# A change to a kernel

A Trainium2 kernel in raw Bass. Each change is traced through the code before it is run; then its result is given, and at the end why.

## The inputs

The reference program's inputs, by name, type and shape:

~~~text
x: float32 [8, 100, 256]
ctx_512: float32 [8, 1444, 64]
L0_xattn_Wq: float32 [256, 256]
L0_xattn_Wkv_expand: float32 [512, 64]
L0_xattn_Wout: float32 [256, 256]
L0_ffn_router_w: float32 [8, 256]
L0_ffn_gate_up_proj: float32 [8, 256, 1024]
L0_ffn_down_proj: float32 [8, 512, 256]
L0_ffn_shared_gate_w: float32 [256, 512]
L0_ffn_shared_up_w: float32 [256, 512]
L0_ffn_shared_down_w: float32 [512, 256]
L1_xattn_Wq: float32 [2048, 256]
L1_xattn_w_kc_q: float32 [16, 128, 192]
L1_xattn_w_kc_kv: float32 [16, 128, 64]
L1_xattn_W_qr: float32 [16, 192, 64]
L1_xattn_W_kr: float32 [16, 64, 64]
L1_xattn_Wo: float32 [256, 2048]
L1_ffn_w_gate: float32 [1024, 256]
L1_ffn_w_up: float32 [1024, 256]
L1_ffn_w_down: float32 [256, 1024]
L1_ffn_ln_weight: float32 [1024]
~~~

## The kernel

This version passes the check below. Parts that the changes do not touch are left out, as marked.

~~~python
from contextlib import ExitStack
import concourse.bass as bass
from concourse import mybir
F32 = mybir.dt.float32
F32R = mybir.dt.float32r
BF16 = mybir.dt.bfloat16
ALU = mybir.AluOpType
ACT = mybir.ActivationFunctionType
AX = mybir.AxisListType
B, S, D = 8, 100, 256
T = B * S
HT = T // 2
DC = D // 128
LC, CD = 1444, 64
NH, HD = 16, 16
HS = 32
HG = 4
NG = NH // HG
NE, FI = 8, 512
FM = FI // 128
QK, QB, RD = 128, 192, 64
KT = 12
KP = -(-LC // KT)
KL = LC - (KP - 1) * KT
GH = NH // 2
GQ = GH * S
MT = -(-NH * S // 128)
MN = 482
MSTART = (0, 481, 962)
F1 = 1024
FC = F1 // 128
SLOTS = NG * KT
LAG = 3
KEEP_AT, TURN_AT, SPREAD_AT = 3, 4, 5
X_SLOT = 0
KEY_SLOT = (7, 9, 11)
BIG_SLOT = (1, 4, 7, 10)
LAT_SLOT = (4, 7, 10, 12)
M_SLOT = (14, 18, 22, 24, 26, 28, 30, 32, 34, 36, 37, 39, 40)
MX_SLOT = 42
OUT_SLOT = 8
XQ_SLOT, GU_SLOT = 17, (19, 21)
SQ_SLOT, QH_SLOT = 22, (25, 27, 29, 31)
HQ_SLOT, DOWN_SLOT = 35, 38
X4_SLOT, H_NORM_SLOT = 12, 24
ROTATE_SLOT = (4, 5, 7, 8, 10, 11)
LN_EPS, RMS_EPS, Q_EPS, Q_MAX = 1e-5, 1e-6, 1e-5, 127.0
ROUND = 12582912.0
MASKED = -1e30
ITEMS = (NE + 1) * FM * 2
EBUF = 3
PT_BUF, PS_BUF = 3, 4
KV_BUF = 3
def key_rows(t):
    return KP if t < KL else KP - 1
def key_start(t):
    return t * KP if t <= KL else KL * KP + (t - KL) * (KP - 1)
def m_rows(i):
    return min(128, NH * S - 128 * i)
def max_bank(b, i):
    return 0 if b == 0 and i % 2 else 4
def build(nc, x, ctx_in, wq0, wkv0, wout0, router, gate_up, down, sh_gate, sh_up, sh_down,
          wq1, kcq, kckv, wqr, wkr, wo1, fg, fu, fd, lnw, rope_q, rope_kc, rope_ks, out):
    with ExitStack() as ctx:
        def sem(name):
            return ctx.enter_context(nc.semaphore(name))
        total = 212544
        slab_at = -(-nc.sbuf_base // 64) * 64
        ctx.enter_context(nc.sbuf_tensor("slab", [128, total // 4 + 16], F32))
        cursor = [0]
        def size_of(shape, dt):
            n = 2 if dt == BF16 else 4
            for d in shape[1:]:
                n *= d
            return -(-n // 32) * 32
        def place(name, shape, dt=F32):
            at = cursor[0]
            cursor[0] += size_of(shape, dt)
            assert cursor[0] <= total, (name, cursor[0])
            return nc.alloc_sbuf_tensor_at(name, shape, dt, offset=slab_at + at)
# ... lines 81 to 124 left out
        wo_n = place("wo_n", [128, DC, NH * QK])
        woT = [place(f"woT{i}", [QK, 2, D]) for i in range(2)]
        end_1 = cursor[0]
        cursor[0] = after_fixed
        wq1_n = place("wq1_n", [QK, NH, D])
        kcq_n = place("kcq_n", [QK, NH, QB])
        fw = place("fw", [128, 2 * F1])
        fq = [place(f"fq{i}", [128, 2 * F1], BF16) for i in range(3)]
        end_2 = cursor[0]
        cursor[0] = after_fixed
        kv = [place(f"kv{i}", [KP, KT, 2 * CD + 1], F32R) for i in range(KV_BUF)]
        craw = [place(f"craw{i}", [KP, KT, CD]) for i in range(2)]
        ropekc = place("ropekc", [KP, KT, CD])
        ropeks = place("ropeks", [KP, KT, CD])
        kcos = place("kcos", [KP, 2, CD])
        ksin = place("ksin", [KP, 2, CD])
        kraw = place("kraw", [KP, 2, CD])
        ctu = place("ctu", [128, GQ])
        ct = place("ct", [128, GQ])
        lnw_b = place("lnw_b", [S, F1])
        sums = [place(f"sums{i}", [CD + 1, HT]) for i in range(2)]
        y = [place(f"y{i}", [S, D]) for i in range(2)]
        end_3 = cursor[0]
        after_stage = max(end_1, end_2, end_3)
        cursor[0] = after_stage
        xnT = place("xnT", [128, DC, T])
        xn = place("xn", [S, B, D])
        wqT = place("wqT", [128, DC, NG, 128])
# ... lines 153 to 165 left out
        cursor[0] = turned_once
# ... lines 167 to 171 left out
        cursor[0] = turned_once
        oT = place("oT", [128, DC, S])
        ao = place("ao", [S, D])
        cursor[0] = after_stage + size_of([128, DC, T], F32)
# ... lines 176 to 182 left out
        cursor[0] = after_stage + 3 * size_of([128, DC, T], F32)
        yT = place("yT", [128, DC, T])
        cursor[0] = after_stage
# ... lines 186 to 205 left out
        ps = ctx.enter_context(nc.psum_tensor("ps", [128, 8, 512], F32))
# ... lines 207 to 211 left out
        tails_set = sem("tails_set")
        ld_rk, ld_lnw = sem("ld_rk"), sem("ld_lnw")
# ... lines 214 to 220 left out
        qb_product, qb_kept_a, qb_kept_v = sem("qb_product"), sem("qb_kept_a"), sem("qb_kept_v")
# ... lines 222 to 233 left out
            sem("sc_turned"), sem("sc_kept"), sem("sc_spread"), sem("sc_spread_kept"))
        xr_ready, gu_done, silu_done, h_ready, down_done = (
            sem("xr_ready"), sem("gu_done"), sem("silu_done"), sem("h_ready"), sem("down_done"))
        y_kept_a, y_kept_v, y_turned, x2_ready = sem("y_kept_a"), sem("y_kept_v"), sem("y_turned"), sem("x2_ready")
        var3_ready, rstd3_ready, xn3_ready, x3_turned, x3_kept = (
            sem("var3_ready"), sem("rstd3_ready"), sem("xn3_ready"), sem("x3_turned"), sem("x3_kept"))
        craw_clear, kv_ready, k_turned, k_kept = (
            sem("craw_clear"), sem("kv_ready"), sem("k_turned"), sem("k_kept"))
        qbig_done, rope_done, q_done, q_hi, q_lo = (
            sem("qbig_done"), sem("rope_done"), sem("q_done"), sem("q_hi"), sem("q_lo"))
        m_done, m_reduced, m_turned, m_kept = sem("m_done"), sem("m_reduced"), sem("m_turned"), sem("m_kept")
        max_row = [sem(f"max_row{i}") for i in range(2)]
        s_done, ph_ready, pl_ready, pv_done = (
            sem("s_done"), sem("ph_ready"), sem("pl_ready"), sem("pv_done"))
# ... lines 248 to 257 left out
        SET_UP = 7 + NE
        ST1 = 16
        block = ctx.enter_context(nc.Block())
        def load_expert(sp, e):
            g, d, s = egu[e % EBUF], edn[e % EBUF], ld_e[e % EBUF]
            if e == 0:
                sp.dma_start(g[:, :, 0:FI], sh_gate.rearrange("(c p) n -> p c n", p=128)).then_inc(s, 16)
                sp.dma_start(g[:, :, FI:2 * FI], sh_up.rearrange("(c p) n -> p c n", p=128)).then_inc(s, 16)
                sp.dma_start(d[:, :, :], sh_down.rearrange("(m p) n -> p m n", p=128)).then_inc(s, 16)
            else:
                sp.dma_start(g[:, :, :], gate_up[e - 1].rearrange("(c p) n -> p c n", p=128)).then_inc(s, 16)
                sp.dma_start(d[:, :, :], down[e - 1].rearrange("(m p) n -> p m n", p=128)).then_inc(s, 16)
        def load_ternary(sp, i):
            if i:
                sp.wait_ge(w_scaled, i)
            dst = fw[:, :].rearrange("p (r n) -> p r n", r=2 if i == 2 else FC)
            sp.dma_start(dst, (fg, fu, fd)[i].rearrange("(r p) n -> p r n", p=128)).then_inc(ld_f[i], 16)
        def expert_loaded(e):
            return 32 * (e // EBUF + 1) + (16 if e % EBUF == 0 else 0)
        def load_keys(sp, b):
            if b >= 2:
                sp.wait_ge(kv_ready, KT // 2 * (b - 1))
            c = craw[b % 2]
            sp.dma_start(c[0:KP - 1, :, :], ctx_in[b, 0:(KP - 1) * KT, :].rearrange("(p t) d -> p t d", t=KT)).then_inc(ld_craw[b % 2], 16)
            sp.dma_start(c[KP - 1:KP, 0:KL, :], ctx_in[b, (KP - 1) * KT:LC, :].rearrange("(p t) d -> p t d", t=KL)).then_inc(ld_craw[b % 2], 16)
        def store_y(sp, b):
            sp.wait_ge(y_ready, b + 1)
            sp.dma_start(out[b], y[b % 2][:, :]).then_inc(y_stored[b % 2], 16)
        @block.sync
        def _(sp):
# ... lines 288 to 303 left out
            sp.wait_ge(out0_done, B)
            sp.wait_ge(o0_kept, B)
            sp.wait_ge(x1_ready, B)
            sp.wait_ge(xn2_turned, B)
            for e in range(EBUF):
                load_expert(sp, e)
            load_ternary(sp, 1)
            for e in range(EBUF, NE + 1):
                sp.wait_ge(down_done, 2 * FM * (e - EBUF + 1))
                load_expert(sp, e)
                if e == 5:
                    load_ternary(sp, 2)
            sp.wait_ge(qb_product, NH)
            sp.wait_ge(fq_turned, 6)
            sp.dma_start(ropekc[0:KP - 1, :, :], rope_kc[0:(KP - 1) * KT, :].rearrange("(p t) d -> p t d", t=KT)).then_inc(ld_rk, 16)
            sp.dma_start(ropeks[0:KP - 1, :, :], rope_ks[0:(KP - 1) * KT, :].rearrange("(p t) d -> p t d", t=KT)).then_inc(ld_rk, 16)
            sp.dma_start(lnw_b[:, :], lnw.rearrange("(a n) -> a n", a=1).to_broadcast([S, F1])).then_inc(ld_lnw, 16)
            sp.wait_ge(craw_clear, 2)
            sp.dma_start(ropekc[KP - 1:KP, 0:KL, :], rope_kc[(KP - 1) * KT:LC, :].rearrange("(p t) d -> p t d", t=KL)).then_inc(ld_rk, 16)
            sp.dma_start(ropeks[KP - 1:KP, 0:KL, :], rope_ks[(KP - 1) * KT:LC, :].rearrange("(p t) d -> p t d", t=KL)).then_inc(ld_rk, 16)
            load_keys(sp, 0)
            load_keys(sp, 1)
            for b in range(B):
                sp.wait_ge(m_kept, b + 1)
                if b >= 2:
                    sp.wait_ge(s_done, SLOTS * (b - 1))
                row = ql[b % 2][CD:CD + 1, :].bitcast(F32)
                for i0, n in ((0, MT - 1), (MT - 1, 1)):
                    w = m_rows(i0)
                    sp.dma_start(row[:, 128 * i0:128 * i0 + n * w].rearrange("a (i q) -> a i q", q=w),
# ... lines 334 to 340 left out
            for i in range(2):
                sp.wait_ge(y_stored[i], 16 * B // 2)
        def rotate_keys(pool, step, b, j):
            c, k = craw[b % 2], kv[b % KV_BUF]
            h = CD // 2
            r, t = slice(0, key_rows(2 * j)), slice(2 * j, 2 * j + 2)
            if j == 0:
                pool.wait_ge(ld_craw[b % 2], 32 * (b // 2 + 1))
                if b >= KV_BUF:
                    pool.wait_ge(pv_done, SLOTS * (b - KV_BUF + 1))
            nc.gpsimd.tensor_tensor(kcos[r, :, :], c[r, t, :], ropekc[r, t, :], ALU.mult)
            nc.gpsimd.tensor_tensor(ksin[r, :, 0:h], c[r, t, h:CD], ropeks[r, t, 0:h], ALU.mult)
            step(nc.gpsimd.tensor_tensor(ksin[r, :, h:CD], c[r, t, 0:h], ropeks[r, t, h:CD], ALU.mult))
            step(nc.gpsimd.tensor_tensor(kraw[r, :, :], kcos[r, :, :], ksin[r, :, :], ALU.add))
            step(nc.gpsimd.tensor_copy(k[r, t, CD:2 * CD], kraw[r, :, :]))
            nc.gpsimd.tensor_tensor(k[r, t, 0:CD], kraw[r, :, :], k[r, t, CD:2 * CD].bitcast(F32), ALU.subtract)\
                .then_inc(kv_ready, 1)
            pool.wait_ge(kv_ready, KT // 2 * b + j + 1)
        def norm_x4(pool, power, b):
            pool.wait_ge(var4_ready, b + 1)
            power(rstd4[:, :], veps4[:, :], S).then_inc(rstd4_ready, 1)
        def norm_h(pool, power, b):
            pool.wait_ge(varh_ready, b + 1)
            power(rstdh[:, :], vh[:, :], S).then_inc(rstdh_ready, 1)
        @block.gpsimd
        def _(pool):
            steps = [0]
            def step(ins):
                steps[0] += 1
                ins.then_inc(pool_step, 1)
                pool.wait_ge(pool_step, steps[0])
            def power(dst, src, rows):
                return nc.gpsimd.tensor_tensor(dst, src, mhalf[0:rows, 0:src.shape[1]], ALU.pow)
            step(nc.gpsimd.memset(ident[:, :], 0.0))
            step(nc.gpsimd.affine_select(out=ident[:, :], in_=ident[:, :], compare_op=ALU.not_equal, fill=1.0,
                                         base=0, pattern=[[-1, 128]], channel_multiplier=1))
            nc.gpsimd.tensor_copy(ident_bf[:, :], ident[:, :]).then_inc(set_up, 1)
            nc.gpsimd.memset(mhalf[:, :], -0.5).then_inc(set_up, 1)
            nc.gpsimd.memset(ones[:, :], 1.0).then_inc(set_up, 1)
            nc.gpsimd.memset(wqT[:, :, :, :], 0.0).then_inc(set_up, 1)
            nc.gpsimd.memset(wkT[:, :, :], 0.0).then_inc(set_up, 1)
            nc.gpsimd.memset(vaug[:, :, :, HD:HD + 1], 1.0).then_inc(set_up, 1)
            for e in range(NE):
                nc.gpsimd.memset(order[:, e:e + 1], float(NE - e)).then_inc(set_up, 1)
            step(nc.gpsimd.memset(mask[:, :], 0.0))
            nc.gpsimd.affine_select(out=mask[:, :], in_=mask[:, :], compare_op=ALU.is_ge, fill=MASKED,
# ... lines 387 to 390 left out
            for i in range(B + 2):
                if i < B:
                    pool.wait_ge(s0_max, i + 1)
                    nc.gpsimd.tensor_tensor(sm[i % 2][:, :, :], sm[i % 2][:, :, :],
                                            mx0[i % 2][:, :].unsqueeze(2).to_broadcast([S, NH, S]),
                                            ALU.subtract).then_inc(s0_shifted, 1)
                if i >= 2:
                    b = i - 2
                    pool.wait_ge(var2_ready, b + 1)
                    power(rstd[:, b:b + 1], veps[:, b:b + 1], S).then_inc(rstd2_ready, 1)
            for i in range(3):
                pool.wait_ge(w_abs, i + 1)
                nc.gpsimd.partition_all_reduce(wsum[:, i:i + 1], wcol[:, i:i + 1], 128,
                                               bass.bass_isa.ReduceOp.add).then_inc(w_mean, 1)
                pool.wait_ge(w_quant, 2 * i + 1)
                step(nc.gpsimd.tensor_scalar(fw[:, :], fw[:, :], winv[:, i:i + 1], 1.0, ALU.mult, ALU.min))
                step(nc.gpsimd.tensor_scalar(fw[:, :], fw[:, :], -1.0, ROUND, ALU.max, ALU.add))
                nc.gpsimd.tensor_scalar(fq[i][:, :], fw[:, :], ROUND, None, ALU.subtract).then_inc(w_scaled, 1)
                pool.wait_ge(w_scaled, i + 1)
                pool.wait_ge(w_quant, 2 * i + 2)
            pool.wait_ge(var3_ready, 1)
            power(rstd[:, :], veps[:, :], S).then_inc(rstd3_ready, 1)
            pool.wait_ge(qb_product, NH)
            pool.wait_ge(fq_turned, 6)
            pool.wait_ge(ld_rk, 32)
            for i in range(KV_BUF):
                step(nc.gpsimd.memset(kv[i][:, :, 2 * CD:2 * CD + 1].bitcast(F32), 1.0))
            for i in range(2):
                nc.gpsimd.memset(craw[i][:, :, :], 0.0).then_inc(craw_clear, 1)
                step(nc.gpsimd.memset(nmx[i][:, :], 0.0))
                nc.gpsimd.memset(kh1[i][CD:CD + 1, :].bitcast(F32), 1.0).then_inc(tails_set, 1)
                pool.wait_ge(tails_set, i + 1)
            pool.wait_ge(ld_rk, 64)
            for b in range(2):
                for j in range(KT // 2):
                    rotate_keys(pool, step, b, j)
            for b in range(B):
                for s in range(SLOTS):
                    k = SLOTS * b + s
                    pool.wait_ge(ph_ready, k + 1)
                    if k >= PS_BUF:
                        pool.wait_ge(pv_done, k - PS_BUF + 1)
                    r = slice(0, key_rows(k % KT))
                    nc.gpsimd.tensor_tensor(pl[k % PS_BUF][r, :], pt[k % PT_BUF][r, :], ph[k % PS_BUF][r, :].bitcast(F32),
                                            ALU.subtract).then_inc(pl_ready, 1)
                    if b and s == X4_SLOT:
# ... lines 437 to 447 left out
        def _(pe):
            mm, turn = nc.tensor.matmul, nc.tensor.transpose
            def job_bank(n):
                if n >= 4:
                    pe.wait_ge(w_kept, n - 3)
                return ps[:, 4 + n % 4, :]
# ... lines 454 to 487 left out
            def proj_bank():
                if job >= 4:
                    pe.wait_ge(proj_kept_v if job % 2 else proj_kept_a, (job - 4) // 2 + 1)
                return ps[:, job % 4, :]
            for n in range(2):
# ... lines 493 to 512 left out
            def stage_turn(i):
                pe.wait_ge(st_kept, i + 1 if i < 2 else i - 1 + 2)
                o = ps[:, 4 + i % 2, :]
                if i < 8:
# ... lines 517 to 550 left out
            for step in range(B + 3):
# ... lines 552 to 582 left out
                if 2 <= step <= B + 1:
                    b = step - 2
                    pe.wait_ge(ao_ready, b + 1)
                    if b:
                        pe.wait_ge(xn2_kept, b - 1) if b > 1 else None
                        pe.wait_ge(x1_ready, b)
                    for c in range(DC):
# ... lines 590 to 595 left out
                if step >= 3:
                    b = step - 3
                    pe.wait_ge(xn2_ready, b + 1)
                    pe.wait_ge(x1_ready, min(b + 2, B))
                    for c in range(DC):
                        last = turn(ps[:, 7, S * c:S * c + S], xn[:, b, 128 * c:128 * c + 128], ident[0:S, 0:S])
# ... lines 602 to 611 left out
            for h in range(NH):
                if h >= 4:
                    pe.wait_ge(qb_kept_v if h % 2 else qb_kept_a, (h - 4) // 2 + 1)
                for c in range(DC):
                    last = mm(ps[:, h % 4, QB * c:QB * c + QB], wq1_n[:, h, 128 * c:128 * c + 128], kcq_n[:, h, :],
                              start=True, stop=True)
                last.then_inc(qb_product, 1)
            pe.wait_ge(score_ready, 1)
            for b in range(B):
# ... lines 621 to 658 left out
            for b in range(B):
                if b >= 4:
                    pe.wait_ge(x2_ready, b - 3)
                for c in range(DC):
                    last = turn(ps[0:S, 4 + b % 4, 128 * c:128 * c + 128], yT[:, c, S * b:S * b + S], ident[:, :])
# ... lines 664 to 679 left out
            def turn_x3(b):
                pe.wait_ge(xn3_ready, b + 1)
                for c in range(DC):
                    last = turn(ps[:, 4, S * c:S * c + S], xn3[:, 128 * c:128 * c + 128], ident[0:S, 0:S])
                last.then_inc(x3_turned, 1)
            def q_big(b, g):
                if g == 0:
                    pe.wait_ge(x3_kept, b + 1)
                if NG * b + g:
                    pe.wait_ge(rope_done, NG * b + g)
                for i in range(HG):
                    h = HG * g + i
                    for c in range(DC):
                        mm(ps[:, 4, S * i:S * i + S], wqb[:, c, h, 0:128], x3T[:, c, :], start=c == 0, stop=c == DC - 1)
                for i in range(HG // 2):
                    h = HG * g + 2 * i
                    for c in range(DC):
                        last = mm(ps[:, 5, S * i:S * i + S], wqt[:, c, h:h + 2, :].rearrange("p h q -> p (h q)"),
                                  x3T[:, c, :], start=c == 0, stop=c == DC - 1)
                last.then_inc(qbig_done, 1)
            def q_latent(b, g):
                k = NG * b + g
                pe.wait_ge(rope_done, k + 1)
                if k:
                    pe.wait_ge(q_lo, k)
                if g == 2 and b >= 2:
                    pe.wait_ge(x3_ready, b - 1)
                for i in range(HG):
                    h = HG * g + i
                    for j in range(3):
                        last = mm(ps[0:CD, 6, S * i:S * i + S], amat[:, h, j, :],
                                  xyz[k % 2][:, j, i, :], start=j == 0, stop=j == 2)
                last.then_inc(q_done, 1)
            def turn_keys(b, j):
                pe.wait_ge(kv_ready, KT // 2 * b + 2 * j + 2)
                if 3 * b + j:
                    pe.wait_ge(k_kept, 3 * b + j)
                if j == 0 and b >= 2:
                    pe.wait_ge(c_ready, NG * (b - 1))
                for t in range(4 * j, 4 * j + 4):
                    at = key_start(t) - key_start(4 * j)
                    last = turn(ps[:, 7, at:at + key_rows(t)], kv[b % KV_BUF][0:key_rows(t), t, 0:2 * CD].bitcast(F32),
                                ident[0:key_rows(t), 0:key_rows(t)])
                last.then_inc(k_turned, 1)
            def max_tile(b, i):
                k = MT * b + i
                if i == 0:
                    pe.wait_ge(q_lo, NG * (b + 1))
                    pe.wait_ge(k_kept, 3 * (b + 1))
                behind = 2 if b == 0 and i else 1
                if k >= behind:
                    pe.wait_ge(m_reduced, k - behind + 1)
                w = m_rows(i)
                for n in range(3):
                    last = mm(ps[0:w, max_bank(b, i) + n, 0:MN], qh[b % 2][:, 128 * i:128 * i + w],
                              khl[b % 2][:, MSTART[n]:MSTART[n] + MN], start=True, stop=True)
                last.then_inc(m_done, 1)
            def turn_max(b):
                pe.wait_ge(tails_set, 2)
                pe.wait_ge(m_reduced, MT * (b + 1))
                turn(ps[0:MT, 6, 0:128], nmx[b % 2][:, :], ident[:, :]).then_inc(m_turned, 1)
            def scores(k):
                b, c, t = k // SLOTS, k // KT % NG, k % KT
                if k % SLOTS == 0:
                    pe.wait_ge(max_row[b % 2], 32 * (b // 2 + 1))
                if k >= 2:
                    pe.wait_ge(ph_ready, k - 1)
                keys = slice(key_start(t), key_start(t) + key_rows(t))
                for lhs, rhs, first in ((khl[b % 2], qh[b % 2], True), (kh1[b % 2], ql[b % 2], False)):
                    last = mm(ps[0:key_rows(t), k % 2, 0:HT], lhs[:, keys], rhs[:, HT * c:HT * c + HT],
                              start=first, stop=not first)
                last.then_inc(s_done, 1)
            def values(k):
                b, t, q = k // SLOTS, k % KT, k // KT
                pe.wait_ge(ph_ready, k + 1)
                if t == 0 and q >= 2:
                    pe.wait_ge(c_kept, q - 1)
                r, bank = slice(0, key_rows(t)), ps[:, 2 + q % 2, 0:HT]
                w, hi, lo = kv[b % KV_BUF], ph[k % PS_BUF], pl[k % PS_BUF]
                mm(bank[0:CD + 1, :], w[r, t, CD:2 * CD + 1], hi[r, :], start=t == 0, stop=False)
                mm(bank[0:CD, :], w[r, t, 0:CD], hi[r, :], start=False, stop=False)
                pe.wait_ge(pl_ready, k + 1)
                mm(bank[0:CD + 1, :], w[r, t, CD:2 * CD + 1], lo[r, :], start=False, stop=t == KT - 1).then_inc(pv_done, 1)
            def turn_sums(q):
                pe.wait_ge(sums_kept, q + 1)
                if q:
                    pe.wait_ge(c_ready, q)
                if q % NG == 0 and q // NG + 1 < B:
                    pe.wait_ge(k_kept, 3 * (q // NG + 2))
                for i in range(HG):
                    last = mm(ps[0:S, 7, i:i + 1], sums[q % 2][CD:CD + 1, S * i:S * i + S], ones[CD:CD + 1, 0:1],
                              start=True, stop=True)
                last.then_inc(sums_turned, 1)
            def spread_sums(q):
                a = q % NG // 2
                pe.wait_ge(sums_inverted, q + 1)
                for i in range(HG):
                    last = mm(ps[CD * a:CD * a + CD, 7, S * i:S * i + S], inv[q % 2][:, i:i + 1].to_broadcast([S, CD]),
                              ident[0:S, 0:S], start=True, stop=True)
                last.then_inc(sum_spread, 1)
            def attention_out(b):
                pe.wait_ge(c_ready, NG * (b + 1))
                if b + 2 < B:
                    pe.wait_ge(q_lo, NG * (b + 2) + 2)
                for h in range(GH):
                    last = mm(ps[0:S, 6, 0:D], ct[:, S * h:S * h + S], bmat[:, h, :], start=h == 0, stop=h == GH - 1)
                last.then_inc(o_done, 1)
            def maxima_read(b, s):
                if b + 2 < B:
                    pe.wait_ge(m_reduced, MT * (b + 2) + sum(x < s for x in M_SLOT))
            def turn_xq(b):
                pe.wait_ge(xq_ready, b + 1)
                maxima_read(b, XQ_SLOT)
                o = ps[:, 4, :].bitcast(BF16)
                for c in range(DC):
                    last = turn(o[:, S * c:S * c + S], xq[:, 128 * c:128 * c + 128], ident_bf[0:S, 0:S])
                last.then_inc(xq_turned, 1)
# ... lines 797 to 812 left out
            def turn_hq(b):
                pe.wait_ge(hq_ready, b + 1)
                maxima_read(b, HQ_SLOT)
                o = ps[:, 4, :].bitcast(BF16)
                for f in range(FC):
                    last = turn(o[:, S * f:S * f + S], hq[:, 128 * f:128 * f + 128], ident_bf[0:S, 0:S])
                last.then_inc(hq_turned, 1)
            def ffn_down(b):
                pe.wait_ge(hq_kept, b + 1)
                maxima_read(b, DOWN_SLOT)
                for f in range(FC):
                    last = mm(ps[0:S, 5, 0:D], hqT[:, f, :], wdT[:, f, :], start=f == 0, stop=f == FC - 1)
                last.then_inc(down1_done, 1)
            def feed_forward_read(b, s):
                if s > XQ_SLOT:
                    pe.wait_ge(xq_kept, b + 1)
                if s > GU_SLOT[1]:
                    pe.wait_ge(h1_part, 2 * b + 2)
                if s > HQ_SLOT:
                    pe.wait_ge(hq_kept, b + 1)
                if s > DOWN_SLOT:
                    pe.wait_ge(y_ready, b + 1)
            turn_x3(0)
            q_big(0, 0)
            turn_keys(0, 0)
            for g in range(1, NG):
                q_big(0, g)
                q_latent(0, g - 1)
                if g < 3:
                    turn_keys(0, g)
            q_latent(0, NG - 1)
            pe.wait_ge(tails_set, 2)
            for i in range(MT):
                max_tile(0, i)
            turn_max(0)
            for b in range(B):
                pe.wait_ge(m_kept, b + 1)
                if b >= 2:
                    pe.wait_ge(y_ready, b - 1)
                for s in range(SLOTS):
# ... lines 853 to 899 left out
        def _(act):
            def keep(dst, src, **more):
                return nc.scalar.activation(dst, src, ACT.Copy, **more)
            act.wait_ge(set_up, SET_UP)
# ... lines 904 to 970 left out
            for h in range(0, NH, 2):
                act.wait_ge(qb_product, h + 1)
                o = ps[:, h % 4, 0:DC * QB].rearrange("p (c q) -> p c q", c=DC)
                keep(wqb[:, :, h, :], o[:, :, 0:128])
# ... lines 975 to 996 left out
            def keep_x3(b):
                act.wait_ge(x3_turned, b + 1)
                keep(x3T[:, :, :].rearrange("p c q -> p (c q)"), ps[:, 4, 0:DC * S]).then_inc(x3_kept, 1)
            def keep_q(b, g):
                k = NG * b + g
                act.wait_ge(q_done, k + 1)
                if g == 0 and b >= 2:
                    act.wait_ge(s_done, SLOTS * (b - 1))
                for p in (0, CD):
                    last = nc.scalar.activation(qh[b % 2][p:p + CD, HT * g:HT * g + HT], ps[0:CD, 6, 0:HT], ACT.Copy)
                last.then_inc(q_hi, 1)
            def keep_keys(b, j):
                act.wait_ge(k_turned, 3 * b + j + 1)
                if j == 0 and b >= 2:
                    act.wait_ge(s_done, SLOTS * (b - 1))
                k0 = key_start(4 * j)
                n = key_start(4 * j + 4) - k0
                keep(khl[b % 2][:, k0:k0 + n], ps[:, 7, 0:n])
                keep(kh1[b % 2][0:CD, k0:k0 + n], ps[CD:128, 7, 0:n]).then_inc(k_kept, 1)
            def keep_max(b):
                act.wait_ge(m_turned, b + 1)
                if b >= 2:
                    act.wait_ge(max_row[b % 2], 32 * (b // 2))
                nc.scalar.activation(nmr[b % 2][:, :], ps[0:MT, 6, 0:128], ACT.Copy).then_inc(m_kept, 1)
            def keep_context(q):
                act.wait_ge(pv_done, KT * (q + 1))
                if q >= 2:
                    act.wait_ge(sums_turned, q - 1)
                if q >= NG:
                    act.wait_ge(c_ready, q - NG + 1)
                keep(sums[q % 2][CD:CD + 1, :], ps[CD:CD + 1, 2 + q % 2, 0:HT]).then_inc(sums_kept, 1)
                a = q % NG // 2
                keep(ctu[CD * a:CD * a + CD, HT * (q % 2):HT * (q % 2) + HT], ps[0:CD, 2 + q % 2, 0:HT]).then_inc(c_kept, 1)
            def keep_xq(b):
                act.wait_ge(xq_turned, b + 1)
                o = ps[:, 4, :].bitcast(BF16)
                keep(xqT[:, :, :].rearrange("p c q -> p (c q)"), o[:, 0:DC * S]).then_inc(xq_kept, 1)
            def silu_gate(b):
                act.wait_ge(g_done, b + 1)
                if b:
                    act.wait_ge(hq_ready, b)
                nc.scalar.activation(sg1[:, :].rearrange("p (n q) -> p n q", n=2), ps[0:S, 5:7, :], ACT.Silu,
                                     scale=qsc[:, 2:3]).then_inc(silu1_done, 1)
            def square_h(b):
                act.wait_ge(h1_part, 2 * b + 2)
                nc.scalar.activation(sg1[:, :], h1[:, :], ACT.Square, accum_out=ssq[:, 0:1]).then_inc(h1_square, 1)
            def turn_hq(b):
                act.wait_ge(hq_turned, b + 1)
                o = ps[:, 4, :].bitcast(BF16)
                keep(hqT[:, :, :].rearrange("p f q -> p (f q)"), o[:, 0:FC * S]).then_inc(hq_kept, 1)
            keep_x3(0)
            keep_keys(0, 0)
            for g in range(1, NG):
                keep_q(0, g - 1)
                if g < 3:
                    keep_keys(0, g)
            keep_q(0, NG - 1)
            keep_max(0)
            for b in range(B):
                for s in range(SLOTS):
                    k = SLOTS * b + s
                    act.wait_ge(s_done, k + 1)
                    if k >= PT_BUF:
# ... lines 1060 to 1091 left out
        def _(dve):
            steps = [0]
            tt, ts, stt = nc.vector.tensor_tensor, nc.vector.tensor_scalar, nc.vector.scalar_tensor_tensor
            def step(ins):
                steps[0] += 1
                ins.then_inc(dve_step, 1)
                dve.wait_ge(dve_step, steps[0])
# ... lines 1099 to 1163 left out
            def over(v):
                return v.unsqueeze(2).to_broadcast([S, B, NE])
# ... lines 1166 to 1173 left out
            for h in range(1, NH, 2):
                dve.wait_ge(qb_product, h + 1)
                o = ps[:, h % 4, 0:DC * QB].rearrange("p (c q) -> p c q", c=DC)
                nc.vector.tensor_copy(wqb[:, :, h, :], o[:, :, 0:128])
# ... lines 1178 to 1180 left out
            def scaled_x(e):
                dve.wait_ge(sc_spread_kept, e)
                if e >= 3:
                    dve.wait_ge(gu_done, 2 * FM * (e - 1))
                tt(xr[e % 2][:, :, :], xnT[:, :, :], scB[:, e - 1, :].unsqueeze(1).to_broadcast([128, DC, T]),
                   ALU.mult).then_inc(xr_ready, 1)
            def weight_mean(i):
                dve.wait_ge(ld_f[i], 16)
                nc.vector.tensor_reduce(wcol[:, i:i + 1], fw[:, :], AX.X, ALU.add, apply_absolute_value=True)\
                  .then_inc(w_abs, 1)
                dve.wait_ge(w_mean, i + 1)
                step(ts(wmean[:, i:i + 1], wsum[:, i:i + 1], 1.0 / (F1 * D), Q_EPS, ALU.mult, ALU.max))
                nc.vector.reciprocal(winv[:, i:i + 1], wmean[:, i:i + 1]).then_inc(w_quant, 2)
# ... lines 1194 to 1205 left out
            for n in range(2):
                dve.wait_ge(down_done, ITEMS - 1 + n)
                nc.vector.tensor_copy(yT[:, 1, HT * n:HT * n + HT], ps[:, 2 + n, 0:HT]).then_inc(y_kept_v, 1)
            for b in range(B):
                dve.wait_ge(y_turned, b + 1)
                tt(x_sb[:, b, :], x_sb[:, b, :], ps[0:S, 4 + b % 4, 0:D], ALU.add).then_inc(x2_ready, 1)
            dve.wait_ge(x2_ready, B)
            for b in range(B):
                last = nc.vector.bn_stats(stats[:, b, :], x_sb[:, b, :])
            step(last)
            for b in range(B):
                last = nc.vector.bn_aggr(mv[:, b, :], stats[:, b, :])
            step(last)
            ts(veps[:, :], mv[:, :, 1], LN_EPS, None, ALU.add).then_inc(var3_ready, 1)
            dve.wait_ge(rstd3_ready, 1)
            def norm_x3(b):
                if b:
                    dve.wait_ge(x3_turned, b)
                ts(xn3[:, :], x_sb[:, b, :], mv[:, b, 0:1], rstd[:, b:b + 1], ALU.subtract, ALU.mult).then_inc(xn3_ready, 1)
            def rope(b, g):
                k = NG * b + g
                dve.wait_ge(qbig_done, k + 1)
                if k >= 2:
                    dve.wait_ge(q_done, k - 1)
                o = xyz[k % 2]
                for j in range(2):
                    tt(o[:, j, :, :], ps[:, 4, 0:HT].rearrange("p (i q) -> p i q", i=HG),
                       ropeq[:, j, :].unsqueeze(1).to_broadcast([128, HG, S]), ALU.mult)
                for j in range(2):
                    for a in range(2):
                        last = tt(o[CD * j:CD * j + CD, 2, a:HG:2, :],
                                  ps[CD * a:CD * a + CD, 5, 0:HT // 2].rearrange("p (i q) -> p i q", i=HG // 2),
                                  ropeq[CD * a:CD * a + CD, 2 + j, :].unsqueeze(1).to_broadcast([CD, HG // 2, S]), ALU.mult)
                last.then_inc(rope_done, 1)
            def low_q(b, g):
                k = NG * b + g
                cols = slice(HT * g, HT * g + HT)
                dve.wait_ge(q_hi, k + 1)
                tt(ql[b % 2][0:CD, cols], ps[0:CD, 6, 0:HT], qh[b % 2][0:CD, cols].bitcast(F32), ALU.subtract).then_inc(q_lo, 1)
            def reduce_max(b, i):
                dve.wait_ge(m_done, MT * b + i + 1)
                w = m_rows(i)
                if i == 0 and b >= 2:
                    dve.wait_ge(m_turned, b - 1)
                nc.vector.tensor_reduce(nmx[b % 2][0:w, i:i + 1], ps[0:w, max_bank(b, i):max_bank(b, i) + 3, 0:MN], AX.XY, ALU.max, negate=True)\
                  .then_inc(m_reduced, 1)
            def invert_sums(q):
                dve.wait_ge(sums_turned, q + 1)
                if q >= 2:
                    dve.wait_ge(sum_spread, q - 1)
                nc.vector.reciprocal(inv[q % 2][:, :], ps[0:S, 7, 0:HG]).then_inc(sums_inverted, 1)
            def divide(q):
                dve.wait_ge(sum_spread, q + 1)
                dve.wait_ge(c_kept, q + 1)
                if q >= NG and q % NG == 0:
                    dve.wait_ge(o_done, q // NG)
                a = q % NG // 2
                p, cols = slice(CD * a, CD * a + CD), slice(HT * (q % 2), HT * (q % 2) + HT)
                tt(ct[p, cols], ctu[p, cols], ps[p, 7, 0:HT], ALU.mult).then_inc(c_ready, 1)
            def residual(b):
                dve.wait_ge(o_done, b + 1)
                tt(x_sb[:, b, :], x_sb[:, b, :], ps[0:S, 6, 0:D], ALU.add).then_inc(x3_ready, 1)
                dve.wait_ge(x3_ready, b + 1)
                step(nc.vector.bn_stats(stats4[:, :], x_sb[:, b, :]))
                step(nc.vector.bn_aggr(mv4[:, :], stats4[:, :]))
                ts(veps4[:, :], mv4[:, 1:2], LN_EPS, None, ALU.add).then_inc(var4_ready, 1)
            def quantise_x(b):
# ... lines 1273 to 1283 left out
                ts(qsc[:, 3:4], qsc[:, 4:5], 1.0 / Q_MAX, wmean[0:S, 1:2], ALU.mult, ALU.mult)
                ts(xq[:, :], xn4[:, :], ROUND, Q_MAX, ALU.subtract, ALU.min).then_inc(xq_ready, 1)
            def hidden(b, half):
                dve.wait_ge(silu1_done, b + 1)
                dve.wait_ge(u_done, 2 * b + half + 1)
                cols = slice(512 * half, 512 * half + 512)
                stt(h1[:, cols], ps[0:S, 4, :], qsc[:, 3:4], sg1[:, cols], ALU.mult, ALU.mult).then_inc(h1_part, 1)
            def hidden_norm(b):
                dve.wait_ge(h1_square, b + 1)
                ts(vh[:, :], ssq[:, 0:1], 1.0 / F1, RMS_EPS, ALU.mult, ALU.add).then_inc(varh_ready, 1)
            def quantise_h(b, part):
# ... lines 1295 to 1305 left out
                else:
                    if b:
                        dve.wait_ge(hq_turned, b)
                    ts(hq[:, :], h1[:, :], ROUND, Q_MAX, ALU.subtract, ALU.min).then_inc(hq_ready, 1)
            def result(b):
                dve.wait_ge(down1_done, b + 1)
                if b >= 2:
                    dve.wait_ge(y_stored[b % 2], 16 * (b // 2))
                stt(y[b % 2][:, :], ps[0:S, 5, 0:D], qsc[:, 0:1], x_sb[:, b, :], ALU.mult, ALU.add).then_inc(y_ready, 1)
            norm_x3(0)
            dve.wait_ge(ld_const, 16)
            dve.wait_ge(ld_lnw, 16)
            rope(0, 0)
            for g in range(1, NG):
                rope(0, g)
                low_q(0, g - 1)
            low_q(0, NG - 1)
            norm_x3(1)
            dve.wait_ge(tails_set, 2)
            for i in range(MT):
                reduce_max(0, i)
            for b in range(B):
                for s in range(SLOTS):
                    if (b or s >= KT) and s % KT == TURN_AT:
                        invert_sums(NG * b + s // KT - 1)
                    if (b or s >= KT) and s % KT == SPREAD_AT:
                        divide(NG * b + s // KT - 1)
                    if b + 1 < B:
# ... lines 1334 to 1364 left out
def rope_tables():
    import numpy as np
    def table(length, dim):
        inv = (np.float32(1.0) / np.power(np.float32(10000.0), np.arange(0, dim, 2, dtype=np.float32) / np.float32(dim))).astype(np.float32)
        f = np.arange(length, dtype=np.float32)[:, None] * inv[None, :]
        return np.repeat(np.sin(f), 2, axis=-1), np.repeat(np.cos(f), 2, axis=-1)
# ... lines 1371 to 1376 left out
    rope_q[:, 2] = np.tile(cos_q[:, 128:QB].T, (2, 1))
    rope_q[:, 3] = np.tile(turned[:, 128:QB].T, (2, 1))
# ... lines 1379 to 1381 left out
_INS = ['x', 'ctx_512', 'L0_xattn_Wq', 'L0_xattn_Wkv_expand', 'L0_xattn_Wout', 'L0_ffn_router_w',
# ... lines 1383 to 1385 left out
def kernel(**inputs):
# ... lines 1387 to 1393 left out
    for name in _INS + list(tables):
        a = _np.ascontiguousarray(tables[name] if name in tables else inputs[name])
        arrays[f"in_{name}_dram"] = a
        args.append(nc.dram_tensor(f"in_{name}_dram", a.shape, _mybir.dt.from_np(a.dtype), kind="ExternalInput").ap())
    args.append(nc.dram_tensor("out_0_dram", (B, S, D), F32, kind="ExternalOutput").ap())
# ... lines 1399 to 1402 left out
~~~

## The check

Each version is built for the chip and then run in the instruction-level simulator with its race detector on. The run must end, and the outputs must be finite and agree with the reference within bounds. A version can fail by a data race, a semaphore race, a deadlock, NaN or inf, wrong values, a read of memory that it has not written, or a refusal by the build. The simulator fills memory that was never written with NaN and refuses most reads of bytes that still belong to an earlier tile.

## Change 1, to the kernel above

~~~diff
--- before.py
+++ after.py
@@ -57,8 +57,11 @@
     return t * KP if t <= KL else KL * KP + (t - KL) * (KP - 1)
 def m_rows(i):
     return min(128, NH * S - 128 * i)
+FREE_FROM = next(i for i in range(MT) if (128 * (i + 1) - 1) // HT + 1 == NG)
 def max_bank(b, i):
-    return 0 if b == 0 and i % 2 else 4
+    return 4 if b or (i >= FREE_FROM and i % 2) else 0
+def groups_for(i):
+    return (min(128 * (i + 1), NH * S) - 1) // HT + 1
 def build(nc, x, ctx_in, wq0, wkv0, wout0, router, gate_up, down, sh_gate, sh_up, sh_down,
           wq1, kcq, kckv, wqr, wkr, wo1, fg, fu, fd, lnw, rope_q, rope_kc, rope_ks, out):
     with ExitStack() as ctx:
@@ -128,22 +131,26 @@
         cursor[0] = after_fixed
         wq1_n = place("wq1_n", [QK, NH, D])
         kcq_n = place("kcq_n", [QK, NH, QB])
+        after_qb = cursor[0]
         fw = place("fw", [128, 2 * F1])
         fq = [place(f"fq{i}", [128, 2 * F1], BF16) for i in range(3)]
         end_2 = cursor[0]
         cursor[0] = after_fixed
-        kv = [place(f"kv{i}", [KP, KT, 2 * CD + 1], F32R) for i in range(KV_BUF)]
+        kv = [place(f"kv{i}", [KP, KT, 2 * CD + 1], F32R) for i in range(2)]
         craw = [place(f"craw{i}", [KP, KT, CD]) for i in range(2)]
         ropekc = place("ropekc", [KP, KT, CD])
         ropeks = place("ropeks", [KP, KT, CD])
         kcos = place("kcos", [KP, 2, CD])
         ksin = place("ksin", [KP, 2, CD])
         kraw = place("kraw", [KP, 2, CD])
+        y = [place(f"y{i}", [S, D]) for i in range(2)]
+        assert cursor[0] <= after_qb
+        cursor[0] = after_qb
+        kv += [place(f"kv{i}", [KP, KT, 2 * CD + 1], F32R) for i in range(2, KV_BUF)]
         ctu = place("ctu", [128, GQ])
         ct = place("ct", [128, GQ])
         lnw_b = place("lnw_b", [S, F1])
         sums = [place(f"sums{i}", [CD + 1, HT]) for i in range(2)]
-        y = [place(f"y{i}", [S, D]) for i in range(2)]
         end_3 = cursor[0]
         after_stage = max(end_1, end_2, end_3)
         cursor[0] = after_stage
@@ -237,8 +244,8 @@
         y_kept_a, y_kept_v, y_turned, x2_ready = sem("y_kept_a"), sem("y_kept_v"), sem("y_turned"), sem("x2_ready")
         var3_ready, rstd3_ready, xn3_ready, x3_turned, x3_kept = (
             sem("var3_ready"), sem("rstd3_ready"), sem("xn3_ready"), sem("x3_turned"), sem("x3_kept"))
-        craw_clear, kv_ready, k_turned, k_kept = (
-            sem("craw_clear"), sem("kv_ready"), sem("k_turned"), sem("k_kept"))
+        kv_ready, k_turned, k_kept = (
+            sem("kv_ready"), sem("k_turned"), sem("k_kept"))
         qbig_done, rope_done, q_done, q_hi, q_lo = (
             sem("qbig_done"), sem("rope_done"), sem("q_done"), sem("q_hi"), sem("q_lo"))
         m_done, m_reduced, m_turned, m_kept = sem("m_done"), sem("m_reduced"), sem("m_turned"), sem("m_kept")
@@ -307,22 +314,20 @@
             sp.wait_ge(xn2_turned, B)
             for e in range(EBUF):
                 load_expert(sp, e)
+            sp.wait_ge(qb_product, NH)
+            for dst, src in ((ropekc, rope_kc), (ropeks, rope_ks)):
+                sp.dma_start(dst[0:KP - 1, :, :], src[0:(KP - 1) * KT, :].rearrange("(p t) d -> p t d", t=KT)).then_inc(ld_rk, 16)
+                sp.dma_start(dst[KP - 1:KP, 0:KL, :], src[(KP - 1) * KT:LC, :].rearrange("(p t) d -> p t d", t=KL)).then_inc(ld_rk, 16)
+            load_keys(sp, 0)
+            load_keys(sp, 1)
             load_ternary(sp, 1)
             for e in range(EBUF, NE + 1):
                 sp.wait_ge(down_done, 2 * FM * (e - EBUF + 1))
                 load_expert(sp, e)
                 if e == 5:
                     load_ternary(sp, 2)
-            sp.wait_ge(qb_product, NH)
             sp.wait_ge(fq_turned, 6)
-            sp.dma_start(ropekc[0:KP - 1, :, :], rope_kc[0:(KP - 1) * KT, :].rearrange("(p t) d -> p t d", t=KT)).then_inc(ld_rk, 16)
-            sp.dma_start(ropeks[0:KP - 1, :, :], rope_ks[0:(KP - 1) * KT, :].rearrange("(p t) d -> p t d", t=KT)).then_inc(ld_rk, 16)
             sp.dma_start(lnw_b[:, :], lnw.rearrange("(a n) -> a n", a=1).to_broadcast([S, F1])).then_inc(ld_lnw, 16)
-            sp.wait_ge(craw_clear, 2)
-            sp.dma_start(ropekc[KP - 1:KP, 0:KL, :], rope_kc[(KP - 1) * KT:LC, :].rearrange("(p t) d -> p t d", t=KL)).then_inc(ld_rk, 16)
-            sp.dma_start(ropeks[KP - 1:KP, 0:KL, :], rope_ks[(KP - 1) * KT:LC, :].rearrange("(p t) d -> p t d", t=KL)).then_inc(ld_rk, 16)
-            load_keys(sp, 0)
-            load_keys(sp, 1)
             for b in range(B):
                 sp.wait_ge(m_kept, b + 1)
                 if b >= 2:
@@ -398,6 +403,13 @@
                     b = i - 2
                     pool.wait_ge(var2_ready, b + 1)
                     power(rstd[:, b:b + 1], veps[:, b:b + 1], S).then_inc(rstd2_ready, 1)
+            pool.wait_ge(qb_product, NH)
+            for i in range(2):
+                step(nc.gpsimd.memset(kv[i][:, :, 2 * CD:2 * CD + 1].bitcast(F32), 1.0))
+            pool.wait_ge(ld_rk, 64)
+            for b in range(2):
+                for j in range(KT // 2):
+                    rotate_keys(pool, step, b, j)
             for i in range(3):
                 pool.wait_ge(w_abs, i + 1)
                 nc.gpsimd.partition_all_reduce(wsum[:, i:i + 1], wcol[:, i:i + 1], 128,
@@ -410,20 +422,13 @@
                 pool.wait_ge(w_quant, 2 * i + 2)
             pool.wait_ge(var3_ready, 1)
             power(rstd[:, :], veps[:, :], S).then_inc(rstd3_ready, 1)
-            pool.wait_ge(qb_product, NH)
             pool.wait_ge(fq_turned, 6)
-            pool.wait_ge(ld_rk, 32)
-            for i in range(KV_BUF):
+            for i in range(2, KV_BUF):
                 step(nc.gpsimd.memset(kv[i][:, :, 2 * CD:2 * CD + 1].bitcast(F32), 1.0))
             for i in range(2):
-                nc.gpsimd.memset(craw[i][:, :, :], 0.0).then_inc(craw_clear, 1)
                 step(nc.gpsimd.memset(nmx[i][:, :], 0.0))
                 nc.gpsimd.memset(kh1[i][CD:CD + 1, :].bitcast(F32), 1.0).then_inc(tails_set, 1)
                 pool.wait_ge(tails_set, i + 1)
-            pool.wait_ge(ld_rk, 64)
-            for b in range(2):
-                for j in range(KT // 2):
-                    rotate_keys(pool, step, b, j)
             for b in range(B):
                 for s in range(SLOTS):
                     k = SLOTS * b + s
@@ -724,11 +729,11 @@
             def max_tile(b, i):
                 k = MT * b + i
                 if i == 0:
-                    pe.wait_ge(q_lo, NG * (b + 1))
                     pe.wait_ge(k_kept, 3 * (b + 1))
-                behind = 2 if b == 0 and i else 1
-                if k >= behind:
-                    pe.wait_ge(m_reduced, k - behind + 1)
+                if i == 0 or b == 0:
+                    pe.wait_ge(q_lo, NG * b + (NG if b else groups_for(i)))
+                if k:
+                    pe.wait_ge(m_reduced, k - 1 if b == 0 and i >= FREE_FROM else k)
                 w = m_rows(i)
                 for n in range(3):
                     last = mm(ps[0:w, max_bank(b, i) + n, 0:MN], qh[b % 2][:, 128 * i:128 * i + w],
@@ -832,18 +837,22 @@
                     pe.wait_ge(hq_kept, b + 1)
                 if s > DOWN_SLOT:
                     pe.wait_ge(y_ready, b + 1)
+            turn_keys(0, 0)
             turn_x3(0)
             q_big(0, 0)
-            turn_keys(0, 0)
-            for g in range(1, NG):
-                q_big(0, g)
-                q_latent(0, g - 1)
-                if g < 3:
-                    turn_keys(0, g)
-            q_latent(0, NG - 1)
+            turn_keys(0, 1)
+            q_big(0, 1)
+            q_latent(0, 0)
+            turn_keys(0, 2)
             pe.wait_ge(tails_set, 2)
-            for i in range(MT):
-                max_tile(0, i)
+            for g in range(NG):
+                if g + 2 < NG:
+                    q_big(0, g + 2)
+                if g + 1 < NG:
+                    q_latent(0, g + 1)
+                for i in range(MT):
+                    if groups_for(i) == g + 1:
+                        max_tile(0, i)
             turn_max(0)
             for b in range(B):
                 pe.wait_ge(m_kept, b + 1)
@@ -1044,13 +1053,13 @@
                 act.wait_ge(hq_turned, b + 1)
                 o = ps[:, 4, :].bitcast(BF16)
                 keep(hqT[:, :, :].rearrange("p f q -> p (f q)"), o[:, 0:FC * S]).then_inc(hq_kept, 1)
+            keep_keys(0, 0)
             keep_x3(0)
-            keep_keys(0, 0)
+            keep_keys(0, 1)
+            keep_q(0, 0)
+            keep_keys(0, 2)
             for g in range(1, NG):
-                keep_q(0, g - 1)
-                if g < 3:
-                    keep_keys(0, g)
-            keep_q(0, NG - 1)
+                keep_q(0, g)
             keep_max(0)
             for b in range(B):
                 for s in range(SLOTS):
@@ -1316,14 +1325,19 @@
             dve.wait_ge(ld_const, 16)
             dve.wait_ge(ld_lnw, 16)
             rope(0, 0)
-            for g in range(1, NG):
-                rope(0, g)
-                low_q(0, g - 1)
-            low_q(0, NG - 1)
+            rope(0, 1)
+            low_q(0, 0)
+            for g in range(NG):
+                if g + 2 < NG:
+                    rope(0, g + 2)
+                if g + 1 < NG:
+                    low_q(0, g + 1)
+                if g == 0:
+                    dve.wait_ge(tails_set, 2)
+                for i in range(MT):
+                    if groups_for(i) == g + 1:
+                        reduce_max(0, i)
             norm_x3(1)
-            dve.wait_ge(tails_set, 2)
-            for i in range(MT):
-                reduce_max(0, i)
             for b in range(B):
                 for s in range(SLOTS):
                     if (b or s >= KT) and s % KT == TURN_AT:
~~~

### Trace

1. The hunks, in order.
 - `FREE_FROM`, `groups_for` and a new `max_bank`: PSUM banks 0-2 or 4-6 for batch 0's max tiles.
 - SBUF layout: `kv[0..1]`, `craw`, rope tables, temporaries and `y` over `wq1_n`/`kcq_n`; `kv[2]` onward from `after_qb`.
 - `craw_clear` removed.
 - SP: rope and key loads move ahead of `load_ternary(1)`.
 - Pool: tail memsets of `kv[0..1]` and 12 `rotate_keys` calls move ahead of the ternary loop; `craw` memset removed.
 - `max_tile`: new `q_lo` and `m_reduced` waits.
 - PE: `turn_keys(0, 0)` ahead of `turn_x3(0)`; max tiles interleaved.
 - ACT: `keep_keys(0, 0)` ahead of `keep_x3(0)`.
 - DVE: `rope`, `low_q` and `reduce_max` interleaved; `norm_x3(1)` after them.

2. Space, relative to `after_fixed`. `wq1_n` 16384 + `kcq_n` 12288 = 28672 = `after_qb`. Each `kv` is 12·129·4 = 6192, rounded to 6208. Two give 12416, `craw` 6144 makes 18560, rope tables 6144 make 24704, three temporaries 1536 make 26240, `y` 2048 makes 28288. The assert holds. Then `kv[2]` 6208, `ctu`/`ct` 6400, `lnw_b` 4096 and `sums` 3200 end at 48576. `end_2` is 28672 + 8192 + 12288 = 49152, still larger, so these sums raise nothing.

3. Does the early key work overwrite live bytes? The bytes below 28672 belonged to `wq1_n` and `kcq_n`. Their readers are the 16 product groups, each ending `last.then_inc(qb_product, 1)`. SP and Pool both wait `qb_product, NH` before their first write there. `kv[2]`, over `fw`, is still set after `fq_turned, 6`; `lnw_b` too. Batches 0 and 1 rotate into `kv[0]` and `kv[1]` only. `y` is written last of all. Closed.

4. Is removed zeroing of `craw` read as unwritten memory? KP = 121, KL = 1444 − 1440 = 4. The loads fill rows 0-119 for t 0-11 and row 120 for t 0-3. `rotate_keys` uses `key_rows(2 * j)`: 121 for j = 0, 1 (t 0-3), 120 for j = 2..5. Row 120, t ≥ 4 is never touched, in the rope tables either. `ld_rk` reaches 64 with four DMAs, and Pool waits for all 64. Each `ld_craw` waits for 32, both DMAs. Closed.

5. Does the new SP/Pool order form a cycle? SP waits for the products, loads rope and keys, then waits `w_scaled, 1`. Pool needs only products, `ld_rk` and `ld_craw` for the rotation; `b >= KV_BUF` is false. It then serves `w_abs`. DVE defines `weight_mean` after its product copies, so its wait on `w_mean` cannot hold back `qb_product`. Expert loads 0-2 precede SP's wait. No cycle appears.

6. Max tiles. MT = 13, HT = 400. `FREE_FROM` is 9, since 1279 // 400 + 1 = 4 while tile 8 gives 1151 // 400 + 1 = 3. Groups are tiles 0-2, 3-5, 6-8, 9-12. Tiles 9 and 11 use banks 4-6, the rest 0-2. For k = 1..8 the wait is `m_reduced, k`, the immediately preceding tile. k = 9 waits 8 and uses other banks, after `q_lo, 4`, which follows every `rope` and `low_q` read of banks 4-6. k = 10 waits 9, covering tile 8; k = 11 waits 10, covering tile 9; k = 12 waits 11, covering tile 10. For b = 1, k = 13 waits 13. `turn_max` waits 13 before bank 6. Closed.

7. The interleaving. PE: keys 0, x3, big 0, keys 1, big 1, latent 0, keys 2; ACT keeps keys 0, x3, keys 1, q 0, keys 2, the same order. At g = 0, big 2 needs `rope_done` 2 and latent 1 needs `q_lo` 1; DVE has done rope 0, rope 1, low 0. DVE's rope 2 needs `qbig_done` 3 and `q_done` 1, and low 1 needs `q_hi` 2. At g = 1, big 3 and latent 2 need `rope_done` 3 and `q_lo` 2; at g = 2, latent 3 needs `rope_done` 4 and `q_lo` 3, all issued on DVE before reduces that PE reaches later. `nmx` is safe behind `tails_set, 2`. It runs through.

8. `turn_keys(0, 0)` now comes before `turn_x3(0)`. Which wait protects bank 7? It writes `ps[:, 7, at:at + key_rows(t)]`, columns 0-483, all partitions. Its waits are `kv_ready, 2`, met long before because rotation now precedes the ternary work; `k_kept` is skipped as 3·0 + 0 = 0; the `b >= 2` wait is skipped.

9. Who used bank 7 before? The loop of y transposes writes `ps[0:S, 4 + b % 4, ...]`, so b = 3 and b = 7 use bank 7. DVE reads it with `tt(x_sb[:, b, :], x_sb[:, b, :], ps[0:S, 4 + b % 4, 0:D], ALU.add).then_inc(x2_ready, 1)`. PE's last printed wait in that loop, at b = 7, is `x2_ready, 4`, which covers b = 3 only. The read for b = 7 produces `x2_ready` 8, and no printed PE line asks for it.

10. What ordered it before? The old first call, `turn_x3(0)`, waits `xn3_ready, 1`. DVE emits that after `dve.wait_ge(x2_ready, B)`, so the old key transposes came behind all eight reads. `kv_ready` formerly also followed Pool's wait on `var3_ready`, itself after those reads. Both chains are gone for `turn_keys(0, 0)`.

11. Could something else order them? PE's own program order says nothing about DVE's read. Lines 664 to 679 stand between the y loop and the helpers and are left out; a wait there on `x2_ready` 8 would close this. DVE's code from the y copies to `norm_x3` is printed and produces only `x2_ready`, `var3_ready` and its own steps there, so only a wait derived from those could serve. The Trainium skill's PSUM page states that TensorE writing and VectorE reading one bank and quadrant at once is a collision, not an arbitrated access; here columns 0-255 of partitions 0-99 overlap too, so even the data is at risk.

12. Does the early `keep_keys(0, 0)` overwrite `yT` or `xnT` by overlay? It follows `k_turned, 1`, and the skill's TensorE page states that matmuls complete in program order, so the y transposes have read `yT`. The exact overlay lines are left out.

13. Forecast: the layout, unwritten rows, max tiles and queue order hold. The remaining fault is bank 7: the first key transposes lost the indirect wait for DVE's residual add of batch 7. On the printed lines these accesses are unordered, which the race detector should report. The omitted PE lines are the one reservation.

Verdict before the run: it fails with a data race (chance of passing: 33 in 100).

### Result

The version failed with a data race.

~~~text
PsumBankConflict: PSUM bank conflict (core 0): PE WRITE(ps) and the earlier DVE READ(ps) both use PSUM bank 7, partitions 0-31, and nothing orders them: the earlier instruction is DVE instruction #255 and engine PE is only synchronized with DVE instructions through #251.
Prior Instruction I-12666 : DVE TensorTensor wait:S[y_turned]>=8 out=[dt.float32@x_sb_49_set+1792:[[2048, 100], [1, 256]]] in=[dt.float32@x_sb_49_set+1792:[[2048, 100], [1, 256]], dt.float32@ps_set+3584:[[4096, 100], [1, 256]]] op=AluOpType.add  update:S[x2_ready]++1
Current Instruction I-3723 :  PE Matmult wait:S[kv_ready]>=2 out=[dt.float32@ps_set+3584:[[4096, 128], [1, 121]]] in=[dt.float32@ident_50_set:[[128, 121], [1, 121]], dt.float32@kv0_103_set:[[1548, 121], [1, 128]]] start_tensor_calc=True stop_tensor_calc=True is_transpose=True tile_size=(128, 128) tile_position=(0, 0) 
~~~

## Trying a fix

Steps 8 to 10 found this fault. DVE #255, whose add waits `y_turned` 8, is batch 7's bank-7 read; PE knows DVE only through #251, which is `x2_ready` 4. I-3723 is the first `turn_keys(0, 0)` transpose, waiting only `kv_ready` 2.

~~~diff
--- before.py
+++ after.py
@@ -838,4 +838,5 @@
                 if s > DOWN_SLOT:
                     pe.wait_ge(y_ready, b + 1)
+            pe.wait_ge(x2_ready, B)
             turn_keys(0, 0)
             turn_x3(0)
~~~

`x2_ready` 8 arrives only after all eight residual adds, so the key transposes follow every read of banks 4 to 7. DVE's adds need only `y_turned`, which PE issues earlier, so no cycle forms. Keys still precede `turn_x3(0)`. The remaining risk is a left-out overlay: `keep_keys(0, 0)` may write bytes that were formerly protected by the later `xn3_ready`, or another reordered access may now show. Chance of passing: 84 in 100.

The patched version passed the check.

The run confirms that waiting for the eighth residual add orders the first key transpose, and that no further fault shows in the simulator (the patched version was not run on a chip). The patch cures the fault. It gives up the overlap of `turn_keys(0, 0)` with the adds but keeps it ahead of `turn_x3(0)`. Waiting for `xn3_ready` 1 there would also serve, with more order than needed.

## Why change 1 failed

The deciding rule is that two engines' accesses to one PSUM bank in the same 32-partition quadrant need an order between them, even where each engine keeps its own. Before the change, `turn_x3(0)` supplied it through `xn3_ready`. The Trainium skill's PSUM page adds that the chip does not arbitrate such a pair: overlap raises an error and can corrupt the read. A chip is exposed to harm when they overlap (not run).

The trace in hindsight. The forecast was right, and steps 8 to 10 decided it.

One clause is false. Step 11 says that DVE's code "from the y copies to `norm_x3`" produces "only `x2_ready`, `var3_ready` and its own steps". The y copies also raise `y_kept_v`, and `norm_x3` raises `xn3_ready`. Neither orders the failing pair: the first precedes the adds, and PE waits for the second only after `turn_keys(0, 0)`.

Step 11 left open a wait in the omitted PE lines; the message settles that nothing ordered the pair. Step 12 could not check the overlays; the patched version's pass shows no fault there in the simulator. It likewise clears steps 5 to 7 of deadlock in the simulator only.

To carry over. When a change moves the first write of a PSUM bank ahead of another call, list the waits which that call and the moved producer used to supply. Then check that some wait still covers every other engine's last access to that bank in the quadrants written, counting the semaphore value for the last trip of the earlier loop.
